# A change to a kernel

A Trainium2 kernel in raw Bass. Each change is traced through the code before it is run; then its result is given, and at the end why.

## The inputs

From the reference program:

~~~python
kernel_name = 'mk_gnn_preln_d2_gnn_r16_56b960'
~~~

The reference program's inputs, by name, type and shape:

~~~text
x: float32 [6250, 256]
src: int32 [100000]
dst: int32 [100000]
edge_weight1: float32 [100000, 1]
node_vec1: float32 [6250, 1]
L0_gnn_Wq: float32 [256, 256]
L0_gnn_bq: float32 [256]
L0_gnn_Wk: float32 [256, 256]
L0_gnn_bk: float32 [256]
L0_gnn_Wv: float32 [256, 256]
L0_gnn_bv: float32 [256]
L1_gnn_att_w1: float32 [513, 256]
L1_gnn_att_b1: float32 [256]
L1_gnn_att_w2: float32 [256, 1]
L1_gnn_att_b2: float32 [1]
L1_gnn_mlp_w1: float32 [256, 256]
L1_gnn_mlp_b1: float32 [256]
L1_gnn_mlp_w2: float32 [256, 256]
L1_gnn_mlp_b2: float32 [256]
~~~

## The kernel

This version passes the check below. Parts that the changes do not touch are left out, as marked.

~~~python
import itertools
import math
from contextlib import ExitStack
import concourse.bass as bass
from concourse import mybir
F32 = mybir.dt.float32
BF16 = mybir.dt.bfloat16
I32 = mybir.dt.int32
I16 = mybir.dt.int16
ALU = mybir.AluOpType
ACT = mybir.ActivationFunctionType
AX = mybir.AxisListType
P = 128
NODES, DIM, HEADS = 6250, 256, 8
DH = DIM // HEADS
EDGES = 100000
SPAN = 2
ROWS = P - 1
STRIPES = (slice(0, P - 16), slice(P - 16, ROWS))
NB = -(-NODES // ROWS)
NP_ = NB * ROWS
ET = -(-EDGES // (SPAN * P)) * SPAN
# ... lines 23 to 27 left out
AW = HEADS * HD
TW = DIM + 1
# ... lines 30 to 34 left out
G = 8
class Links:
    def __init__(self, eng, sem, base=0):
        self.eng, self.sem, self.base, self.n = eng, sem, base, 0
# ... lines 39 to 41 left out
    def wait(self, back=0):
        self.eng.wait_ge(self.sem, self.base + (self.n - back))
class Mem:
    pass
class Stage(ExitStack):
# ... lines 47 to 49 left out
    def sem(self, name):
        handle = self.enter_context(self.nc.semaphore(f"{self.tag}_{name}"))
        self.sems.append(handle)
        return handle
    def gather_sem(self, m, name):
        return m.ctx.enter_context(self.nc.semaphore(f"{self.tag}_{name}"))
    def close_stage(self):
        with self.nc.Block() as block:
            @block.gpsimd
            def _(pool):
# ... lines 60 to 67 left out
def consts(nc, m):
    with Stage(nc, "consts") as ctx:
        sem = ctx.sem
        pool_done, load_done = sem("const_pool"), sem("const_load")
        with nc.Block() as block:
            @block.gpsimd
            def _(pool):
# ... lines 75 to 87 left out
                pool.sem_inc(m.nothing, 1)
# ... lines 89 to 96 left out
RT = -(-ET // P)
# ... lines 98 to 100 left out
LOW, HIGH = 7, 17
LEVELS = range(LOW + 1, HIGH + 1)
# ... lines 103 to 110 left out
def fill_signs(nc, m, pool, put):
    ln = Links(pool, put)
    ln.mark(nc.gpsimd.memset(m.sign[:, :, :], 1.0))
    def fill(ap, value):
        ln.wait()
        pool.sem_inc(m.nothing, 1)
        ln.mark(nc.gpsimd.memset(ap, value))
    for level in LEVELS:
        row, size = m.sign[:, level - LOW - 1, :], 1 << (level - LOW)
        want = [turn_sign(level - 1, t) * turn_sign(level, t) for t in range(ET)]
        have = [1.0] * ET
        whole = ET // (2 * size)
# ... lines 123 to 126 left out
        odd = [t for t in range(ET) if want[t] != have[t]]
        for _, run in itertools.groupby(enumerate(odd), lambda it: (it[1] - it[0], want[it[1]])):
            run = [t for _, t in run]
            fill(row[:, run[0]:run[-1] + 1], want[run[0]])
    ln.wait()
# ... lines 132 to 137 stand in the diff
class Products:
    HALF = RB // 2
    STATS = ((0, 4), (4, 8), (8, 12), (12, 16), (16, 20), (20, 20), (20, 23), (23, 26), (26, 28), (28, 30))
    UNITS = 7
    def __init__(self, nc, m, ctx):
        sb = lambda n, s, d=F32: ctx.enter_context(nc.sbuf_tensor(f"qkv_{n}", s, d))
# ... lines 144 to 158 stand in the diff
            sem(n) for n in ("w_in", "vec_in", "split", "parts_out", "bias_in", "eps_in"))
        self.total_in, self.mean_in, self.squared, self.root_in, self.inverse, self.norm_in = (
            sem(n) for n in ("total_in", "mean_in", "squared", "root_in", "inverse", "norm_in"))
        self.normed, self.turned, self.evac, self.qv, self.k, self.qv_out, self.k_out = (
            sem(n) for n in ("normed", "turned", "evac", "qv", "k", "qv_out", "k_out"))
    def stat(self, g, j):
        return self.st[:, g % 2, j, :]
    def load(self, sp, g):
        if g >= 2:
            sp.wait_ge(self.turned, (g - 1) * RB)
        src = self.m.in_x.rearrange("(b p) d -> p b d", p=ROWS)[:, g * RB:(g + 1) * RB]
        for rows in STRIPES:
# ... lines 171 to 176 left out
    def store(self, sp, h):
        sp.wait_ge(self.qv_out, (h + 1) * self.HALF)
        to = self.m.d_qv.rearrange("(b p) d -> p b d", p=ROWS)[:, h * self.HALF:(h + 1) * self.HALF]
        for rows in STRIPES:
            sp.dma_start(to[rows], self.rows[rows, h % 2]).then_inc(self.rows_out[h % 2], 16)
    def sync_vectors(self, sp):
        m = self.m
        for n, b in enumerate((m.in_bq, m.in_bv, m.in_bk)):
            sp.dma_start(self.vec[32 * n:32 * n + 32, :], b.rearrange("(p c) -> p c", c=8)).then_inc(self.vec_in, 16)
    def sync_weights(self, sp):
        m = self.m
        for n, w in enumerate((m.in_wq, m.in_wv, m.in_wk)):
            sp.dma_start(self.wts[:, n], w.rearrange("(c p) n -> p c n", p=P)).then_inc(self.w_in, 16)
        sp.wait_ge(self.split, 7)
# ... lines 191 to 199 stand in the diff
        ln.mark(V.memset(self.ones3[:, :], 1.0))
        dve.wait_ge(self.vec_in, 48)
        ln.mark(V.tensor_copy(parts[:, 0, :], self.vec[:, :]))
        ln.wait()
        ln.mark(V.tensor_tensor(self.rest[:, :], self.vec[:, :], parts[:, 0, :], ALU.subtract))
        ln.wait()
        ln.mark(V.tensor_copy(parts[:, 1, :], self.rest[:, :]))
        ln.wait()
        ln.mark(V.tensor_tensor(self.rest[:, :], self.rest[:, :], parts[:, 1, :], ALU.subtract))
        ln.wait()
        ln.mark(V.tensor_copy(parts[:, 2, :], self.rest[:, :]))
        ln.wait()
        dve.sem_inc(self.split, 1)
# ... lines 213 to 218 left out
    def turn(self, pe, n):
# ... lines 220 to 225 left out
        last.then_inc(self.turned, 1)
# ... lines 227 to 232 left out
    def tensor(self, pe, count):
        for n in range(self.done, self.done + count):
# ... lines 235 to 244 left out
            if n:
                pe.wait_ge(self.k_out, n)
# ... lines 247 to 251 left out
    def stats(self, act, g, first, last):
        A, stat = self.nc.scalar, self.stat
        for s in range(first, last):
            kind, b = divmod(s, RB)
            row = self.x[:, g % 2, b, :]
            if kind == 0:
# ... lines 258 to 261 left out
                A.activation(self.junk[:, b % 2, :], row, ACT.Identity, accum_out=stat(g, 0)[:, b:b + 1]).then_inc(self.total_in, 1)
# ... lines 263 to 265 left out
            elif kind == 1:
# ... lines 267 to 272 left out
                if b == RB - 1:
                    act.wait_ge(self.eps_in, 1)
                    act.wait_ge(self.squared, (g + 1) * RB)
                    A.activation(stat(g, 3), stat(g, 2), ACT.Sqrt, scale=1.0 / DIM, bias=self.eps[:, 0:1]).then_inc(self.root_in, 1)
# ... lines 277 to 280 left out
    def evacuate(self, act, n):
        act.wait_ge(self.turned, n + 1)
        if n >= 4:
            act.wait_ge(self.k, n - 3)
        self.nc.scalar.copy(self.hT[:, n % 4].rearrange("p c n -> p (c n)"), self.pt[:, n % 2, 0:2 * P]).then_inc(self.evac, 1)
# ... lines 286 to 288 left out
    def scalar(self, act, count):
        A = self.nc.scalar
        for u in range(self.unit_at, self.unit_at + count):
# ... lines 292 to 300 left out
            elif part == 5:
                h, b = divmod(n, self.HALF)
                act.wait_ge(self.qv, n + 1)
                if b == 0 and h >= 2:
                    act.wait_ge(self.rows_out[h % 2], 32 * (h // 2))
                A.copy(self.rows[:, h % 2, b, :], self.pj[:, 0, :]).then_inc(self.qv_out, 1)
            else:
                act.wait_ge(self.k, n + 1)
                A.copy(self.m.keys[:, n * AW:n * AW + DIM], self.pj[:, 1, 0:DIM]).then_inc(self.k_out, 1)
        self.unit_at += count
        assert self.unit_at <= NB * self.UNITS
class Order:
    def __init__(self, nc, m, ctx, tag, key_in, other_in, weighed, e):
        sb = lambda n, s, d: ctx.enter_context(nc.sbuf_tensor(f"{tag}_{n}", s, d))
        sem = lambda n: ctx.sem(f"{tag}_{n}")
# ... lines 316 to 334 stand in the diff
ACT_ROWS = (2, 2, 1, 2, 3, 2, 0)
ACT_COLS_FULL = (2, 2, 2, 1, 0, 2)
FINISH_AT = {1: 1, 2: 2, 5: 3, 7: 4, 9: 5}
def sort_both(nc, m, by_dst, by_src):
    with Stage(nc, "sorts") as ctx:
        sb = lambda n, s, d: ctx.enter_context(nc.sbuf_tensor(f"sort_{n}", s, d))
        pb = lambda n, s: ctx.enter_context(nc.psum_tensor(f"sort_{n}", s, F32))
        sem = ctx.sem
        guest = Products(nc, m, ctx)
        D = Order(nc, m, ctx, "by_dst", m.in_dst, m.in_src, False, by_dst)
        S = Order(nc, m, ctx, "by_src", m.in_src, m.in_dst, True, by_src)
        SC, N = steps_cols(SPAN), steps_cols(SPAN) * P * SPAN * P
        row_i = sb("row_i", [P, 2, RT, P], I32)
        kr = [sb(f"kr{n}", [P, RT * P], F32) for n in range(2)]
        kc = [sb(f"kc{n}", [P, WIDE], F32) for n in range(2)]
# ... lines 350 to 358 stand in the diff
        scol_dst = sb("scol", [P, SC * P * SPAN * 2], I32)
        scol_src = guest.x.rearrange("p n b d -> p (n b d)")[:, 0:SC * P * SPAN * 3].bitcast(I32)
        pk, pw = pb("pk", [P, 2, 512]), pb("pw", [P, 2, 512])
        ps = pw
        put, signed, made, w_zeroed = sem("put"), sem("signed"), sem("made"), sem("w_zeroed")
        END = N_SUB % 2
        FIRST = LOW * (LOW + 1) // 2
        HALVES = ((0, 4), (4, RT))
        halves_done = []
        rows = lambda ap: ap.rearrange("p (j e) -> p j e", e=P)
# ... lines 369 to 371 left out
        with nc.Block() as block:
            @block.sync
            def _(sp):
                def load(o):
                    sp.wait_ge(o.zeroed, 1)
                    for n, src in enumerate((o.key_in, o.other_in)):
                        sp.dma_start(row_i[:, n, 0:FULL, :], src[0:FULL * P, :].rearrange("(j t) e -> t j e", t=P)).then_inc(o.loaded, 16)
                        sp.dma_start(row_i[0:ET - FULL * P, n, FULL, :], src[FULL * P:ET, :]).then_inc(o.loaded, 16)
                def load_weights():
                    sp.wait_ge(w_zeroed, 1)
                    sp.dma_start(rows(wr[0][:, :])[:, 0:FULL, :], m.in_w[0:FULL * P, :].rearrange("(j t) e -> t j e", t=P)).then_inc(S.loaded, 16)
                    sp.dma_start(rows(wr[0][:, :])[0:ET - FULL * P, FULL, :], m.in_w[FULL * P:ET, :]).then_inc(S.loaded, 16)
                def store_sorted(o):
                    sp.wait_ge(o.listed, 1)
                    for n, sorted_ in enumerate((kr[END], wr[END])[0:o.W]):
                        bits = rows(sorted_[:, :]).bitcast(I32)
                        sp.dma_start(o.e.rec[0:FULL * P, n].rearrange("(j t) e -> t j e", t=P), bits[:, 0:FULL, :]).then_inc(o.stored, 16)
                        sp.dma_start(o.e.rec[FULL * P:ET, n], bits[0:ET - FULL * P, FULL, :]).then_inc(o.stored, 16)
                def store_offsets(o):
                    sp.wait_ge(o.ready, 3)
                    sp.dma_start(o.e.off.rearrange("o (j s) -> (o j) s", s=P), o.offT[:, :]).then_inc(o.lines_out, 16)
                    sp.dma_start(o.e.blk[0:1, 1:].rearrange("o (j s) -> (o j) s", s=P), o.blkT[:, :]).then_inc(o.lines_out, 16)
                    sp.dma_start(o.e.blk[0:1, 0:1], m.minus[0:1, 0:1]).then_inc(o.lines_out, 16)
                def store_cols(o):
                    sp.wait_ge(o.spread_out, SPAN * (1 + o.W))
                    sp.dma_start(o.e.cols, scol_of(o)).then_inc(o.lines_out, 16)
# ... lines 398 to 411 left out
                sp.wait_ge(D.cut, 1)
                sp.dma_start(D.e.marks[0:1, P:P + N].rearrange("o (j s x) -> s (o j) x", s=P, x=SPAN * P),
                             part[:, 0].rearrange("s j i e -> s j (i e)")).then_inc(D.lk_out, 16)
                sp.dma_start(D.e.marks[0:1, P - 1:P], m.minus[0:1, 0:1]).then_inc(D.lk_out, 16)
                sp.dma_start(D.e.marks[0:1, P + N:P + N + 1], m.minus[0:1, 0:1]).then_inc(D.lk_out, 16)
                sp.wait_ge(D.lk_out, 48)
                for n, first in enumerate((P - 1, P + SPAN * P)):
                    ends = D.e.marks[0:1, first:first + N].rearrange("o (j s x) -> s (o j) x", s=P, x=SPAN * P)
                    sp.dma_start(D.edge[:, n, :], ends[:, :, 0], allow_slow_non_contiguous=True).then_inc(D.edge_in, 16)
                store_cols(D)
                sp.wait_ge(D.penned, 1)
                sp.dma_start(D.e.pens.rearrange("(j s i) n -> s j (i n)", s=P, i=SPAN), D.pens.rearrange("s j i n -> s j (i n)")).then_inc(D.lines_out, 16)
                guest.store(sp, 3)
                guest.store(sp, 4)
                guest.load(sp, 4)
                for h in range(5, NB // guest.HALF - 1):
# ... lines 428 to 433 stand in the diff
                             S.near_no.rearrange("s j i e -> s j (i e)")).then_inc(S.lk_out, 16)
                for j in range(SC):
# ... lines 436 to 445 stand in the diff
                ln_of = {D: Links(dve, D.dv), S: Links(dve, S.dv)}
                lw = Links(dve, S.wv)
                sm_of = {o: Small(dve, V, ln) for o, ln in ln_of.items()}
                V.memset(row_i[:, :, FULL, :], 0).then_inc(D.zeroed, 1)
                V.memset(wr[0][:, FULL * P:RT * P], 0.0).then_inc(w_zeroed, 1)
                for t in kc:
                    ln_of[D].mark(V.memset(t[:, ET:WIDE], BIG))
                for t in wc:
                    ln_of[S].mark(V.memset(t[:, ET:WIDE], 0.0))
                V.memset(guest.eps[:, :], 1e-5).then_inc(guest.eps_in, 1)
# ... lines 456 to 472 left out
                def network(o, between):
# ... lines 474 to 494 left out
                    def in_halves(t, end):
# ... lines 496 to 498 left out
                        done = []
# ... lines 500 to 525 left out
                    for level in LEVELS:
                        b = at[0] % 2
                        if o.weighed:
                            ln.wait()
                            dve.sem_inc(o.k_ready, 1)
# ... lines 531 to 559 left out
                def finish(o, step):
                    ln, sm, stp, blk_i = ln_of[o], sm_of[o], o.stp, o.blk_i
                    tile, block, lift, off = (stp[:, j, 0:SC] for j in range(4))
                    got, scol = got_of(o), scol_of(o)
# ... lines 564 to 668 left out
            def _(pe):
                T = nc.tensor
                def turn(o, n):
                    to_cols = n % 2 == 0
                    done = FIRST + sum(level - LOW for level in LEVELS[0:(n + 1) // 2]) + LOW * (n // 2)
# ... lines 674 to 693 left out
                def offsets(o):
                    pe.wait_ge(o.placed, 1)
                    T.transpose(ps[0:SC, 0, 0:P], o.stp[:, 3, 0:SC], m.ident[:, :])
                    T.transpose(ps[0:SC, 0, P:2 * P], o.stp[:, 1, 0:SC], m.ident[:, :]).then_inc(o.summed, 1)
                def turn_parts(o, to, rows_of):
                    for i in range(SPAN):
# ... lines 700 to 702 left out
                        last.then_inc(o.turned, 1)
                def all_parts(o):
# ... lines 705 to 708 left out
                    if o.weighed:
                        pe.wait_ge(guest.qv_out, NB)
                        pe.wait_ge(guest.k_out, NB)
# ... lines 712 to 728 left out
            def _(act):
# ... lines 730 to 763 left out
                assert s == N_SUB and guest.unit_at == NB * guest.UNITS
            @block.gpsimd
            def _(pool):
                fill_signs(nc, m, pool, put)
                pool.sem_inc(signed, 1)
                for o in (D, S):
                    pool.wait_ge(o.stored, 32 * o.W)
                    pool.wait_ge(o.ready, 2)
                    pool.sem_inc(m.nothing, 1)
                    for j in range(SC):
# ... lines 774 to 779 stand in the diff
    return psum.rearrange("p b n -> p (b n)")[:, i * 512:i * 512 + SC * P]
def arcosh(nc, ops, ask_sqrt, ask_ln, t, w):
    z, a, r, ln1, q, q2, s = w[1:8]
    ops.ts(a, t, 1.0, None, ALU.subtract)
# ... lines 784 to 804 left out
        self.eng, self.ns, self.ln = eng, ns, ln
# ... lines 806 to 817 left out
def mid_stage(nc, m):
    with Stage(nc, "mid") as ctx:
        sb = lambda n, s, d=F32: ctx.enter_context(nc.sbuf_tensor(f"mid_{n}", s, d))
        pb = lambda n, s: ctx.enter_context(nc.psum_tensor(f"mid_{n}", s, F32))
        sem = ctx.sem
        HALF = RB // 2
        wts, bias = sb("wts", [P, 2, 2, DIM]), sb("bias", [P, DIM])
        hT = sb("hT", [P, 4, 2, P])
# ... lines 826 to 831 left out
        junk, junk2 = sb("junk", [P, 2, DIM], BF16), sb("junk2", [P, 2, DIM], BF16)
# ... lines 833 to 836 left out
        (w_in, blank, x_in, x_used, dv, x1_out, centered, spread_in, var_in, root_in, norm_in, normed, tabled, m_in, ask, answer,
         share_in, turned, evac, proj, c_out, b_out, cleared) = (sem(n) for n in (
             "w_in", "blank", "x_in", "x_used", "dve", "x1_out", "centered", "spread_in", "var_in", "root_in", "norm_in", "normed",
             "tabled", "m_in", "ask", "answer", "share_in", "turned", "evac", "proj", "c_out", "b_out", "cleared"))
        bt_out, hm_out = [sem(f"bt_out{n}") for n in range(2)], [sem(f"hm_out{n}") for n in range(2)]
# ... lines 842 to 844 left out
        exists = lambda g: 0 <= g < ROUNDS
# ... lines 846 to 848 left out
        with nc.Block() as block:
            @block.sync
            def _(sp):
                for n in range(2):
                    sp.dma_start(wts[:, n], m.in_aw1[n * DIM:(n + 1) * DIM, :].rearrange("(c p) n -> p c n", p=P)).then_inc(w_in, 16)
                sp.dma_start(bias[:, :], m.in_ab1.unsqueeze(0).to_broadcast([P, DIM])).then_inc(w_in, 16)
# ... lines 855 to 883 left out
            def _(dve):
# ... lines 885 to 1015 left out
            def _(act):
# ... lines 1017 to 1093 left out
            def _(pe):
# ... lines 1095 to 1118 left out
def fin_stage(nc, m):
    with Stage(nc, "fin") as ctx:
        sb = lambda n, s, d=F32: ctx.enter_context(nc.sbuf_tensor(f"fin_{n}", s, d))
        pb = lambda n, s: ctx.enter_context(nc.psum_tensor(f"fin_{n}", s, F32))
        sem = ctx.sem
        HALF = RB // 2
        wts = sb("wts", [P, 2, 2, DIM])
        vec, rest = sb("vec", [64, 8]), sb("rest", [64, 8])
        parts = sb("parts", [64, 3, 8], BF16)
        bias = sb("bias", [3, 2 * DIM], BF16)
        ones3 = sb("ones3", [3, P], BF16)
        hT, sT = sb("hT", [P, 4, 2, P]), sb("sT", [P, 4, 2, P])
# ... lines 1131 to 1134 left out
        junk, junk_o, junk_y = (sb(n, [P, 2, DIM], BF16) for n in ("junk", "junk_o", "junk_y"))
# ... lines 1136 to 1158 left out
        with nc.Block() as block:
            @block.sync
            def _(sp):
# ... lines 1162 to 1193 left out
            def _(dve):
# ... lines 1195 to 1325 left out
            def _(act):
# ... lines 1327 to 1397 left out
            def _(pe):
# ... lines 1399 to 1401 left out
                def turn(n, rows, pt_half, turned, evac):
# ... lines 1403 to 1406 left out
                    last.then_inc(turned, 1)
# ... lines 1408 to 1412 left out
                for p in range(NB + 6):
                    if p < NB:
                        pe.wait_ge(xc_in, p // HALF + 1)
# ... lines 1416 to 1432 left out
class Starts:
    def __init__(self, eng, tag, off, top, most=G):
        self.eng, self.off, self.top = eng, off, top
        self.regs = [eng.alloc_register(name=f"{tag}_start{j}") for j in range(most)]
    def fetch(self, at, n):
        self.eng.load(self.regs[0:n], self.off[0:1, bass.ds(at, n)])
# ... lines 1439 to 1443 left out
SUPER = ET // SPAN + NB - 1
SG = G // SPAN
WSTEPS = P // HEADS
WG = WSTEPS // G
WINDOWS = SUPER * SPAN // WSTEPS
AGROUPS = WINDOWS * WG
RING = 5
LAG = WG + 1
BODY = RING * WG
AROUNDS = AGROUPS // BODY
assert ET % SPAN == 0 and WINDOWS * WSTEPS == SUPER * SPAN and AROUNDS * BODY == AGROUPS and WG == 2
class Turn:
    def __init__(self, i, h):
        self.i, self.h = i, h
        self.static = isinstance(i, int)
    def plus(self, d):
        q, h = divmod(self.h + d, BODY)
        return Turn(self.i + q if q else self.i, h)
    def exists(self):
        return not self.static or 0 <= self.n < AGROUPS
    @property
    def n(self):
        return self.i * BODY + self.h
    @property
    def window(self):
        return self.i * (BODY // WG) + self.h // WG
    @property
    def slot(self):
        return self.h % RING
    @property
    def wslot(self):
        return self.h // WG
    def turns(self, places):
        return self.i * (BODY // places) + self.h // places + 1
def each_turn(eng, period, extra):
# ... lines 1479 to 1483 left out
    for h in range(BODY):
        period(Turn(AROUNDS - 1, h))
    for h in range(extra):
        period(Turn(AROUNDS, h))
def attention(nc, m, edges):
    with Stage(nc, "at") as ctx:
        sb = lambda n, s, d=F32: ctx.enter_context(nc.sbuf_tensor(f"at_{n}", s, d))
        pb = lambda n, s: ctx.enter_context(nc.psum_tensor(f"at_{n}", s, F32))
        sem = ctx.sem
        SLOT = G * 2 * DIM
        spare = [m.low[:, n * SLOT:(n + 1) * SLOT] for n in range(3)] + [m.tab_c[:, n * SLOT:(n + 1) * SLOT] for n in range(2)]
        ring = [t.rearrange("p (k c) -> p k c", c=2 * DIM) for t in spare]
# ... lines 1496 to 1502 stand in the diff
        pw = sb("pw", [P, BODY // WG, WSTEPS, HEADS])
        pens = sb("pens", [P, BODY // WG, PEN])
        off = sb("off", [1, SUPER], I16)
        blk = sb("blk", [P, 1 + SUPER])
        keep = sb("keep", [P, SUPER])
        sel, selT, pick = sb("sel", [P, HEADS]), sb("selT", [HEADS, WSTEPS, HEADS]), sb("pick", [P, WSTEPS])
        ends = sb("ends", [P, 2, WSTEPS])
        breaks = sb("breaks", [HEADS, BODY // WG, WSTEPS, 2])
# ... lines 1511 to 1514 left out
        fac = sb("fac", [P, HEADS])
        junk = sb("junk", [P, 2, WSTEPS])
        kx = pb("kx", [P, 4, 512])
        out = pb("out", [P, 2, 512])
# ... lines 1519 to 1527 stand in the diff
             "ended", "m1_in", "carried", "m2_in", "came_in", "topped", "cleared", "readied", "taken", "t2_in", "m3_in", "far_rows",
             "far_cols", "p_in", "fac_in", "rescaled"))
        def window_of(t):
            if t.h % WG:
                return None
            w = t.plus(-WG)
            return w if w.exists() else None
        with nc.Block() as block:
            @block.sync
            def _(sp):
# ... lines 1538 to 1551 stand in the diff
                    if t.h % WG == 0:
                        if t.plus(-BODY).exists():
                            sp.wait_ge(readied, t.plus(-BODY).window * 3 + 3)
                        sp.dma_start(pens[:, t.wslot, :],
# ... lines 1556 to 1567 stand in the diff
                        if k % (G // 2) == 0 and t.plus(-RING).exists():
                            pool.wait_ge(weighed, 2 * t.plus(-RING).n + 1 + k // (G // 2))
# ... lines 1570 to 1575 stand in the diff
                TE = nc.tensor
                pe.wait_ge(c_in, 32)
                pe.wait_ge(made, 7)
                starts = Starts(pe, "at_pe", off, (NB - 1) * AW, 2)
                def near(t, p):
                    if not t.exists():
                        return
                    if p % 2 == 0:
                        starts.fetch(t.n * SG + p, 2)
# ... lines 1585 to 1594 left out
                def sums(t, p):
# ... lines 1596 to 1600 left out
                    if p % 2 == 0:
                        pe.wait_ge(weighed, 2 * t.n + p // 2 + 1)
# ... lines 1603 to 1645 left out
            def _(act):
# ... lines 1647 to 1655 left out
                def hot_rows(t):
                    if not t.exists():
                        return
                    act.wait_ge(col_in[t.h], (t.i + 1) * 16)
# ... lines 1660 to 1692 left out
            def _(dve):
# ... lines 1694 to 1734 left out
                def score(t, half):
# ... lines 1736 to 1742 left out
                    V.tensor_reduce(sc[:, k0:k0 + G // 2, :].rearrange("p k h -> p (k h)"), prod[:, k, :].rearrange("p k (h d) -> p (k h) d", d=DH),
                                    axis=AX.X, op=ALU.add).then_inc(scored, 1)
# ... lines 1745 to 1809 left out
class PoolSmall(Small):
# ... lines 1811 to 1813 left out
    def do(self, ins):
        self.ln.mark(ins)
        self.ln.wait()
        self.eng.sem_inc(self.m.nothing, 1)
XB = DIM + 2
XW = XB + DIM
def messages(nc, m, edges):
    with Stage(nc, "ms") as ctx:
        sb = lambda n, s, d=F32: ctx.enter_context(nc.sbuf_tensor(f"ms_{n}", s, d))
        pb = lambda n, s: ctx.enter_context(nc.psum_tensor(f"ms_{n}", s, F32))
        sem = ctx.sem
        PAIRS, DSLOT, LATE = 10, G * TW, WG + 2
        far = m.area[:, 0:PAIRS * SPAN * XW].rearrange("p (k c) -> p k c", c=XW)
        rest = [PAIRS * SPAN * XW]
# ... lines 1828 to 1834 left out
        WSLOTS = BODY // WG
# ... lines 1836 to 1839 left out
        off = rest_of_area(SUPER // 2)[0:1].bitcast(I16)
        SQ, AL, FARM = (given[:, v] for v in range(3))
        DD, Q, E, A, R, ROOT, U, NN, EX, Z, LN, S, OWN = (work[:, v, :] for v in range(13))
        T, DEN, FLAG = Q, DD, U
        hotT = sb("hotT", [P, 2, G * P])
        near_no = sb("near_no", [P, 2, G * P], I16)
# ... lines 1846 to 1852 stand in the diff
        near_c = pb("near_c", [P, 2, 512])
        out = pb("out", [P, 2, 512])
        no_in, point_in = [sem(f"no_in{h}") for h in range(2)], [sem(f"point_in{h}") for h in range(2)]
        col_in = [sem(f"col_in{h}") for h in range(BODY)]
        got = [ctx.gather_sem(m, f"got{h}") for h in range(PAIRS)]
        (c_in, made, hotT_in, near_in, apart, copied, squared, v_in, silu_in, al_in, dv, ab_in, root_in, nn_in, norm_in, ex_in, z_in, ln_in,
         rden_in, a_in, pl, c_ready, weighted, out_in, summed) = (sem(n) for n in (
             "c_in", "made", "hotT_in", "near_in", "apart", "copied", "squared", "v_in", "silu_in", "al_in", "dve", "ab_in", "root_in", "nn_in",
# ... lines 1861 to 1874 left out
        def got_rows(eng, t, p):
            uses = t.i * (BODY * SG // PAIRS) + (t.h * SG + p) // PAIRS + 1
            eng.wait_ge(got[far_slot(t, p)], uses * (16 * SPAN))
        with nc.Block() as block:
            @block.sync
            def _(sp):
                def fetch_col(t):
                    if not t.exists():
                        return
                    old = t.plus(-BODY)
                    if old.exists():
                        sp.wait_ge(weighted, old.n * G + G)
                    sp.dma_start(col[:, t.h, :, :], edges.cols[:, bass.ds(t.n * G, G), :]).then_inc(col_in[t.h], 16)
                def fetch_near(t):
                    if not t.exists():
                        return
                    for rows in STRIPES:
                        sp.dma_start(near_no[rows, t.h % 2, :],
                                     edges.lk[:, bass.ds(t.n * (G * P), G * P)].to_broadcast([rows.stop - rows.start, G * P])).then_inc(no_in[t.h % 2], 16)
                def fetch(t):
                    fetch_col(t.plus(4))
                    sp.wait_ge(hotT_in, t.n + 1)
                    fetch_near(t.plus(2))
                    sp.dma_start(hotT[ROWS:P, t.h % 2, :], edges.w[0:1, bass.ds(t.n * (G * P), G * P)]).then_inc(point_in[t.h % 2], 16)
# ... lines 1899 to 1901 left out
                sp.dma_start(off, edges.off[0:1, 0:SUPER]).then_inc(c_in, 16)
                sp.dma_start(blk, edges.blk[0:1, 0:1 + SUPER].to_broadcast([P, 1 + SUPER])).then_inc(c_in, 16)
                sp.dma_start(r_aw2, m.in_aw2.rearrange("n o -> o n").to_broadcast([P, DIM])).then_inc(c_in, 16)
                sp.dma_start(nb2[:, :], m.in_ab2.unsqueeze(0).to_broadcast([P, 1])).then_inc(c_in, 16)
                sp.dma_start(m.tab_c[ROWS:P].rearrange("o (b d) -> o b d", d=TW)[:, :, 0:DIM],
                             m.in_aw1[2 * DIM:2 * DIM + 1, :].unsqueeze(1).to_broadcast([1, NB, DIM])).then_inc(c_in, 16)
# ... lines 1908 to 1911 left out
            def _(pool):
                GP = nc.gpsimd
                PER = 10
                def reach(sem, value):
                    pool.wait_ge(sem, value)
                    pool.sem_inc(m.nothing, 1)
                def gather(t, p, k):
# ... lines 1919 to 1926 left out
                    pool.indirect_dma_start(out=far_rows(t, p)[:, k, :], out_offset=None, in_=m.d_xr,
                                            in_offset=bass.IndirectOffsetOnAxis(ap=col[:, t.h, SPAN * p + k, 0:1], axis=0)).then_inc(got[far_slot(t, p)], 16)
# ... lines 1929 to 1931 left out
                def finish_and_gather(w, t):
# ... lines 1933 to 1935 left out
                    def settle():
                        ln.wait()
                        pool.sem_inc(m.nothing, 1)
# ... lines 1939 to 1984 left out
            def _(pe):
# ... lines 1986 to 2036 left out
            def _(act):
# ... lines 2038 to 2093 left out
            def _(dve):
# ... lines 2095 to 2186 left out
                def period(t):
                    w, old = window_of(t), t.plus(-LATE)
                    for p in range(SG):
# ... lines 2190 to 2195 left out
                        done, q = pair_before(old, p, 2)
# ... lines 2197 to 2206 left out
                dve.wait_ge(c_in, 80)
                V.tensor_tensor(keep[:, :], blk[:, 1:1 + SUPER], blk[:, 0:SUPER], ALU.is_equal).then_inc(made, 1)
                V.tensor_scalar(nb2[:, :], nb2[:, :], -1.0, None, ALU.mult).then_inc(made, 1)
                V.memset(m.acc_l1[:, 0:TW], 0.0).then_inc(made, 1)
# ... lines 2211 to 2218 left out
def program(nc, ins, out):
# ... lines 2220 to 2223 left out
    with ExitStack() as ctx:
        sb = lambda n, s, d=F32: ctx.enter_context(nc.sbuf_tensor(n, s, d))
        m.ctx = ctx
        dr = lambda n, s, d=F32: nc.dram_tensor(n, s, d).ap()
        m.ramp, m.lane = sb("ramp", [P, P]), sb("lane", [P, 1])
        m.step_no = sb("step_no", [P, SCOL])
        m.minus, m.minus_lane = sb("minus", [P, 1]), sb("minus_lane", [P, 1])
        m.ones, m.ident, m.neg_ln2 = sb("ones", [P, P]), sb("ident", [P, P]), sb("neg_ln2", [P, 1])
        m.nothing = ctx.enter_context(nc.semaphore("nothing"))
        m.d_qv, m.d_x1, m.d_xr = dr("d_qv", (NP_, 2 * DIM)), dr("d_x1", (NP_, DIM)), dr("d_xr", (NP_, XW))
        m.d_bias = dr("d_bias", (3, 3 * DIM), BF16)
        TAB, AREA = NB * TW, (NB + 1) * AW
# ... lines 2236 to 2245 stand in the diff
                e.stride = stride
                e.rec = dr(f"{tag}_rec", (ET, W, P), I32)
                e.cols, e.off = dr(f"{tag}_edge_cols", (P, steps * span, 1 + W), I32), dr(f"{tag}_block_at", (1, steps), I16)
                e.blk = dr(f"{tag}_block", (1, 1 + steps))
                if weighed:
                    e.lk = dr(f"{tag}_near", (1, steps * span * P), I16)
                    e.w = dr(f"{tag}_weights", (1, steps * span * P))
                else:
                    e.marks = dr(f"{tag}_marks", (1, P + steps * span * P + span * P))
                    e.lk = e.marks[:, P:]
                    e.pens = dr(f"{tag}_penalties", (steps * span, PEN))
            sort_both(nc, m, by_dst, by_src)
        m.low, m.tab_c = sb("low", [P, TW + TAB]), sb("tab_c", [P, TAB])
        m.acc_l1, m.tab_a = m.low[:, 0:TAB], m.low[:, TW:TW + TAB]
        attention(nc, m, by_dst)
        mid_stage(nc, m)
        messages(nc, m, by_src)
        fin_stage(nc, m)
def kernel(**inputs):
    import numpy as _np
    import concourse.bacc as _bacc
# ... lines 2267 to 2281 left out
    for i, (shape, dtype) in enumerate(_OUTS):
# ... lines 2283 to 2287 left out
~~~

## The check

Each version is built for the chip and then run in the instruction-level simulator with its race detector on. The run must end, and the outputs must be finite and agree with the reference within bounds. A version can fail by a data race, a semaphore race, a deadlock, NaN or inf, wrong values, a read of memory that it has not written, or a refusal by the build. The simulator fills memory that was never written with NaN and refuses most reads of bytes that still belong to an earlier tile. The race detector takes semaphore waits and drains, with what follows from them, as order. Queue order serves between TensorE's matmuls and transposes, except in the row-tile case below; on another engine it does not order a compute instruction's write after an earlier compute instruction's read, whatever the distance. It also counts as data races, when nothing orders them, two engines on one PSUM bank and 32-partition quadrant, reads included; two matmuls from different row tiles of one tiling mode into one bank and quadrant; and two Pool instructions in which different Q7 cores both read or both write the same 16 partitions, the cores being counted from each operand's start partition. A wait on an engine's compute instruction covers its earlier compute instructions. Most reads of SBUF or PSUM bytes last written under another tensor's name are refused, padding included.

## Change 1, to the kernel above

~~~diff
--- before.py
+++ after.py
@@ -132,6 +132,7 @@
 PEN = P + 4
 def steps_cols(span):
     return -(-(ET // span + NB - 1) // P)
+PRE, FIRST_SLOT = 3, G * 2 * DIM
 RB = 10
 ROUNDS = NB // RB
 assert ROUNDS * RB == NB
@@ -144,15 +145,24 @@
         pb = lambda n, s: ctx.enter_context(nc.psum_tensor(f"qkv_{n}", s, F32))
         sem = ctx.sem
         self.nc, self.m, self.done, self.unit_at = nc, m, 0, 0
-        self.wts = sb("wts", [P, 3, 2, DIM])
-        self.vec, self.rest = sb("vec", [96, 8]), sb("rest", [96, 8])
-        self.parts, self.bias3, self.ones3 = sb("parts", [96, 3, 8], BF16), sb("bias3", [3, 3 * DIM], BF16), sb("ones3", [3, P], BF16)
-        self.x = sb("x", [P, 2, RB, DIM])
-        self.rows = sb("rows", [P, 2, self.HALF, 2 * DIM])
-        self.hT = sb("hT", [P, 4, 2, P])
+        slots, at = m.first_slots, [m.sign_words]
+        def take(n):
+            at[0] += n
+            return slots[:, at[0] - n:at[0]]
+        self.vec, self.rest = take(8)[0:96, :], take(8)[0:96, :]
+        self.parts = take(12)[0:96, :].bitcast(BF16).rearrange("p (n c) -> p n c", c=8)
+        self.ones3 = take(P // 2)[0:3, :].bitcast(BF16)
+        self.eps, m.odd, m.lane_i = take(1), take(1), take(1).bitcast(I32)
+        assert at[0] <= FIRST_SLOT
+        at[0] = FIRST_SLOT
+        self.rows = take(2 * self.HALF * 2 * DIM).rearrange("p (n b d) -> p n b d", n=2, b=self.HALF)
+        self.wts = take(3 * 2 * DIM).rearrange("p (w c n) -> p w c n", w=3, c=2)
+        self.hT = take(4 * 2 * P).rearrange("p (n c e) -> p n c e", n=4, c=2)
+        self.junk, self.junk2 = (take(DIM).bitcast(BF16).rearrange("p (n d) -> p n d", d=DIM) for _ in range(2))
+        assert at[0] <= slots.shape[1]
+        self.x = m.first_x
+        self.bias3 = sb("bias3", [3, 3 * DIM], BF16)
         self.st = sb("st", [P, 2, 6, RB])
-        self.eps = sb("eps", [P, 1])
-        self.junk, self.junk2 = sb("junk", [P, 2, DIM], BF16), sb("junk2", [P, 2, DIM], BF16)
         self.pt, self.pj = pb("pt", [P, 2, 512]), pb("pj", [P, 2, 512])
         self.x_in, self.rows_out = [sem(f"x_in{n}") for n in range(2)], [sem(f"rows_out{n}") for n in range(2)]
         self.w_in, self.vec_in, self.split, self.parts_out, self.bias_in, self.eps_in = (
@@ -191,9 +201,9 @@
         sp.dma_start(m.d_bias.rearrange("n (p c) -> p n c", c=8), self.parts[:, :, :]).then_inc(self.parts_out, 16)
         sp.wait_ge(self.parts_out, 16)
         sp.dma_start(self.bias3[:, :], m.d_bias).then_inc(self.bias_in, 16)
-    def all_stored(self, sp):
+    def all_stored(self, eng):
         for n in range(2):
-            sp.wait_ge(self.rows_out[n], 32 * (NB // RB))
+            eng.wait_ge(self.rows_out[n], 32 * (NB // RB))
     def split_bias(self, dve):
         V, parts = self.nc.vector, self.parts
         ln = Links(dve, self.split)
@@ -316,19 +326,23 @@
         self.key_in, self.other_in, self.weighed, self.e = key_in, other_in, weighed, e
         self.W = 2 if weighed else 1
         SC = steps_cols(SPAN)
-        self.blkT, self.offT = sb("blkT", [SC, P], F32), sb("offT", [SC, P], I16)
+        if weighed:
+            self.blkT, self.offT = m.late_blk[0:SC, :], m.late_off[0:SC, :]
+        else:
+            self.blkT, self.offT = sb("blkT", [SC, P], F32), sb("offT", [SC, P], I16)
         self.blk_i, self.stp, self.tile_i = sb("blk_i", [P, RT], I32), sb("stp", [P, 6, RT], F32), sb("tile_i", [P, SC], I32)
         (self.zeroed, self.loaded, self.dv, self.k_ready, self.k_turned, self.listed, self.stored, self.ready, self.summed, self.cut,
-         self.turned, self.spread_out, self.lines_out, self.lk_out, self.placed) = (sem(n) for n in (
+         self.turned, self.spread_out, self.placed) = (sem(n) for n in (
              "zeroed", "loaded", "dve", "k_ready", "k_turned", "listed", "stored", "ready", "summed", "cut", "turned", "spread_out",
-             "lines_out", "lk_out", "placed"))
+             "placed"))
         self.got_in = ctx.gather_sem(m, f"{tag}_got_in")
         if weighed:
-            self.near_no = sb("near_no", [P, SC, SPAN, P], I16)
+            self.lines_out, self.lk_out = m.late_lines, m.late_near
+            self.near_no = m.late_no
             self.wv, self.w_copied, self.w_moved, self.w_turned = (sem(n) for n in ("dve_w", "w_copied", "w_moved", "w_turned"))
         else:
             self.edge, self.pens = sb("edge", [P, 2, SC], F32), sb("pens", [P, SC, SPAN, PEN], F32)
-            self.edge_in, self.penned = sem("edge_in"), sem("penned")
+            self.edge_in, self.penned, self.lines_out, self.lk_out = (sem(n) for n in ("edge_in", "penned", "lines_out", "lk_out"))
 DST_COLS, DST_ROWS = (0, 0, 1, 1, 1, 1, 1, 1, 1, 1), 1
 SRC_FIRST, SRC_COLS, SRC_ROWS = (1, 6), (0, 0, 0, 0, 0, 1, 1, 1, 1, 1), 2
 ACT_FIRST = (1, 1, 1, 1, 1, 0, 2, 2, 2, 1, 0, 0, 2, 3, 2, 2, 3, 2, 2, 3, 2, 2, 3, 2, 2, 3, 2, 2)
@@ -350,9 +364,9 @@
         wr = [sb(f"wr{n}", [P, RT * P], F32) for n in range(2)]
         wc = [sb(f"wc{n}", [P, WIDE], F32) for n in range(2)]
         mask = sb("mask", [P, 2, WIDE // 2], I32)
-        lane_i = sb("lane", [P, 1], I32)
+        lane_i = m.lane_i
         junk = sb("junk", [P, ET // SPAN], F32)
-        got_all = sb("got", [P, SC * SPAN * 2 * P], I32)
+        got_all = m.late_got
         part_i = sb("part_i", [P, 2, SC, SPAN, P], I32)
         spread = part_i.rearrange("p n j i e -> p (n j i e)")[:, 0:RT * P].bitcast(F32).rearrange("p (j e) -> p j e", e=P)
         part = sb("part", [P, 2, SC, SPAN, P], F32)
@@ -428,6 +442,9 @@
                     guest.store(sp, h)
                 store_sorted(S)
                 guest.store(sp, NB // guest.HALF - 1)
+                sp.wait_ge(D.lines_out, 16 * 5)
+                for h in range(PRE):
+                    sp.dma_start(m.at_col[:, h, :, :], D.e.cols[:, h * G:(h + 1) * G, :]).then_inc(m.at_col_in[h], 16)
                 store_offsets(S)
                 sp.wait_ge(S.cut, 1)
                 sp.dma_start(S.e.lk.rearrange("o (j s x) -> s (o j) x", s=P, x=SPAN * P),
@@ -436,10 +453,6 @@
                     sp.dma_start(S.e.w[0:1, j * SPAN * P * P:(j + 1) * SPAN * P * P].rearrange("o (s i n) -> s (o i) n", i=SPAN, n=P),
                                  got_of(S)[:, j, :, 1, :].bitcast(F32)).then_inc(S.lines_out, 16)
                 store_cols(S)
-                guest.all_stored(sp)
-                sp.wait_ge(S.lk_out, 16)
-                sp.wait_ge(D.lines_out, 16 * 5)
-                sp.wait_ge(S.lines_out, 16 * (4 + SC))
             @block.vector
             def _(dve):
                 V = nc.vector
@@ -774,6 +787,15 @@
                         pool.indirect_dma_start(out=got_of(o)[:, j].rearrange("p i w e -> p (i w e)"), out_offset=None,
                                                 in_=o.e.rec.rearrange("(u i) w e -> u (i w e)", i=SPAN),
                                                 in_offset=bass.IndirectOffsetOnAxis(ap=o.tile_i[:, j:j + 1], axis=0)).then_inc(o.got_in, 16)
+                pool.wait_ge(guest.k_out, NB)
+                guest.all_stored(pool)
+                for h in range(PRE):
+                    pool.wait_ge(m.at_col_in[h], 16)
+                    pool.sem_inc(m.nothing, 1)
+                    for k in range(G):
+                        at = h * FIRST_SLOT + k * 2 * DIM
+                        pool.indirect_dma_start(out=m.first_slots[:, at:at + 2 * DIM], out_offset=None, in_=m.d_qv,
+                                                in_offset=bass.IndirectOffsetOnAxis(ap=m.at_col[:, h, k, 0:1], axis=0)).then_inc(m.at_got[h], 16)
 def sub_of(level, done):
     return LOW * (LOW + 1) // 2 + sum(k for k in LEVELS if k < level) + level - LOW + done
 def place(psum, span, i, SC):
@@ -1496,7 +1518,7 @@
         hotT = m.tab_c[:, 2 * SLOT:2 * SLOT + 2 * G * P].rearrange("p (t n) -> p t n", t=2)
         prod = m.tab_c[:, 2 * SLOT + 2 * G * P:2 * SLOT + 2 * G * P + G * DIM].rearrange("p (k d) -> p k d", d=DIM)
         COLS = BODY
-        col = sb("col", [P, COLS, G, 2], I32)
+        col = m.at_col
         hot = sb("hot", [P, 2, G, P])
         pv = sb("pv", [P, 2, G, HEADS, HD])
         sc = sb("sc", [P, WSTEPS, HEADS])
@@ -1519,9 +1541,9 @@
         pT = pb("pT", [P, 512])
         ps = pb("ps", [P, 512])
         bc_in = [sem(f"bc_in{h}") for h in range(2)]
-        col_in = [sem(f"col_in{h}") for h in range(COLS)]
+        col_in = m.at_col_in
         pen_in = [sem(f"pen_in{h}") for h in range(BODY // WG)]
-        got = [ctx.gather_sem(m, f"got{h}") for h in range(RING)]
+        got = m.at_got
         (c_in, made, hotT_in, hot_in, z_in, kx_in, mixed, scored, weighed, out_in, summed, t1_in, ran, ended, m1_in, carried, m2_in,
          came_in, topped, cleared, readied, taken, t2_in, m3_in, far_rows, far_cols, p_in, fac_in, rescaled) = (sem(n) for n in (
              "c_in", "made", "hotT_in", "hot_in", "z_in", "kx_in", "mixed", "scored", "weighed", "out_in", "summed", "t1_in", "ran",
@@ -1538,14 +1560,14 @@
                 sp.dma_start(off[:, :], edges.off[0:1, 0:SUPER]).then_inc(c_in, 16)
                 sp.dma_start(blk[:, :], edges.blk[0:1, 0:1 + SUPER].to_broadcast([P, 1 + SUPER])).then_inc(c_in, 16)
                 def fetch_col(t):
-                    if not t.exists():
+                    if not t.exists() or t.static and t.n < PRE:
                         return
                     if t.plus(-COLS).exists():
                         sp.wait_ge(hot_in, t.plus(-COLS).n + 1)
                         sp.wait_ge(weighed, 2 * t.plus(-COLS).n + 2)
                     sp.dma_start(col[:, t.h, :, :], edges.cols[:, bass.ds(t.n * G, G), :]).then_inc(col_in[t.h], 16)
                 def fetch(t):
-                    fetch_col(t.plus(2))
+                    fetch_col(t.plus(PRE + 1))
                     if t.plus(-2).exists():
                         sp.wait_ge(kx_in, t.plus(-2).n * SG + SG)
                     sp.dma_start(hotT[:, t.h % 2, :], edges.lk[:, bass.ds(t.n * (G * P), G * P)].to_broadcast([P, G * P])).then_inc(bc_in[t.h % 2], 16)
@@ -1556,12 +1578,13 @@
                                      edges.pens[bass.ds(t.window * WSTEPS, WSTEPS), :].unsqueeze(1).to_broadcast([WSTEPS, HEADS, PEN])).then_inc(pen_in[t.wslot], 16)
                         sp.dma_start(breaks[:, t.wslot, :, :],
                                      edges.pens[bass.ds(t.window * WSTEPS, WSTEPS), P + 1:P + 3].unsqueeze(0).to_broadcast([HEADS, WSTEPS, 2])).then_inc(pen_in[t.wslot], 16)
-                fetch_col(Turn(0, 0))
-                fetch_col(Turn(0, 1))
+                fetch_col(Turn(0, PRE))
                 each_turn(sp, fetch, 0)
             @block.gpsimd
             def _(pool):
                 def gather_rows(t):
+                    if t.static and t.n < PRE:
+                        return
                     pool.wait_ge(col_in[t.h], (t.i + 1) * 16)
                     pool.sem_inc(m.nothing, 1)
                     for k in range(G):
@@ -1570,6 +1593,8 @@
                             pool.sem_inc(m.nothing, 1)
                         pool.indirect_dma_start(out=ring[t.slot][:, k, :], out_offset=None, in_=m.d_qv,
                                                 in_offset=bass.IndirectOffsetOnAxis(ap=col[:, t.h, k, 0:1], axis=0)).then_inc(got[t.slot], 16)
+                pool.wait_ge(m.late_near, 16)
+                pool.wait_ge(m.late_lines, 16 * (4 + steps_cols(SPAN)))
                 each_turn(pool, gather_rows, 0)
             @block.tensor
             def _(pe):
@@ -1846,7 +1871,7 @@
         hot = sb("hot", [P, G, P])
         blk = hot.rearrange("p k n -> p (k n)")[:, 0:1 + SUPER]
         keep = sb("keep", [P, SUPER])
-        col = sb("col", [P, BODY, G, 3], I32)
+        col = m.ms_col
         nb2 = sb("nb2", [P, 1])
         junk = sb("junk", [P, 2, DIM], BF16)
         near_a = pb("near_a", [P, 4, 512])
@@ -2236,10 +2261,21 @@
         m.area = sb("area", [P, AREA])
         m.acc_l0, m.keys = m.area[:, 0:NB * AW], m.area[:, AW:AREA]
         m.kept_h0, m.kept_mink = m.area[:, AREA - 2 * NB:AREA - NB], m.area[:, AREA - NB:AREA]
+        m.ms_col = sb("col", [P, BODY, G, 3], I32)
+        m.at_col = m.ms_col.rearrange("p t k n -> p (t k n)")[:, 0:BODY * G * 2].rearrange("p (t k n) -> p t k n", k=G, n=2)
+        m.at_col_in = [ctx.enter_context(nc.semaphore(f"at_col_in{h}")) for h in range(BODY)]
+        m.at_got = [ctx.enter_context(nc.semaphore(f"at_got{h}")) for h in range(RING)]
+        m.late_lines, m.late_near = ctx.enter_context(nc.semaphore("late_lines")), ctx.enter_context(nc.semaphore("late_near"))
         by_dst, by_src = Mem(), Mem()
         with ExitStack() as early:
             sb_early = lambda n, s, d=F32: early.enter_context(nc.sbuf_tensor(n, s, d))
-            m.sign, m.odd = sb_early("sign", [P, len(LEVELS), ET], BF16), sb_early("odd", [P, 1])
+            SC = steps_cols(SPAN)
+            m.first_slots = sb_early("first_slots", [P, PRE * FIRST_SLOT])
+            m.sign_words = len(LEVELS) * ET // 2
+            m.sign = m.first_slots[:, 0:m.sign_words].bitcast(BF16).rearrange("p (l t) -> p l t", t=ET)
+            m.first_x = sb_early("first_x", [P, 2, RB, DIM])
+            m.late_got, m.late_no = sb_early("late_got", [P, SC * SPAN * 2 * P], I32), sb_early("late_no", [P, SC, SPAN, P], I16)
+            m.late_blk, m.late_off = sb_early("late_blk", [SC, P]), sb_early("late_off", [SC, P], I16)
             consts(nc, m)
             for tag, e, weighed, span, stride in (("by_dst", by_dst, False, SPAN, AW), ("by_src", by_src, True, SPAN, TW)):
                 W, steps = 2 if weighed else 1, steps_cols(span) * P
~~~

### Trace

1. The hunks, in order.
 - `PRE, FIRST_SLOT = 3, G * 2 * DIM` is added.
 - `Products` takes vec, rest, parts, ones3, eps, odd, lane_i, rows, wts, hT and the junks out of `m.first_slots`; x becomes `m.first_x`.
 - `all_stored` takes an engine.
 - The weighed `Order` uses `m.late_blk`, `m.late_off`, `m.late_no`, `m.late_lines`, `m.late_near`.
 - `lane_i` and `got_all` become shared views.
 - Sync in the sorts loads three column groups into `m.at_col` and loses its final waits.
 - Pool in the sorts issues 24 gathers into `m.first_slots`, counted on `m.at_got`.
 - Attention uses `m.at_col`, `m.at_col_in`, `m.at_got`, skips turns 0 to 2, fetches columns four ahead, and Pool waits on the two late semaphores.
 - Messages uses `m.ms_col`. `program` allocates all of it.

2. Constants: NB = ceil(6250/127) = 50, ET = 391*2 = 782, RT = 7, SC = ceil((391+49)/128) = 4, ten levels, SUPER = 440, SLOT = FIRST_SLOT = 4096 words. Does the carving fit? Sign is 10*782/2 = 3910 words; the small takes are 8+8+12+64+1+1+1 = 95, giving 4005 <= 4096. Then rows 2*5*512 = 5120, wts 1536, hT 1024, junks 512. 4096+8192 = 12288 = 3*4096, exactly the shape. Both asserts hold. bf16 views: ones3 64 words = 128 elements; parts 12 words = 3*8; each junk 256 words = 2*256. Every view starts on a whole word and is legal.

3. Is `m.odd` set before use? It is now assigned in `Products.__init__`, after `consts`. The omitted lines of `consts` and the lines that fill odd and lane_i are left out, so nothing is decided there. The eps memset to `guest.eps` is printed and still precedes `eps_in`.

4. Does the prefetch overwrite live data? Pool has passed `pool.wait_ge(o.stored, 32 * o.W)` for S. That store follows `S.listed`, after the S network, the user of the signs. `guest.k_out` at NB = 50 means the last k matmul and its copy are done, so wts and hT have been read, and the earlier ACT instructions, junk writes included, are covered. `rows_out` must reach 32*(50/10) = 160: ten halves, five per parity, two stripes of 16, so 5*32 = 160. Rows and the `d_qv` stores are closed. DVE uses of odd or junk2 on omitted lines cannot be checked.

5. Are the columns in DRAM before `m.at_col` is loaded? D's lines_out: `store_offsets` three, `store_cols` one, pens one, 5*16 = 80 = `16 * 5`. SP waits for it, then each load adds 16 to `at_col_in[h]`, and Pool waits 16 each. Pool's gathers are ordered after them. SP does not wait on these gathers, so no cycle arises.

6. Semaphore trips in attention. Turn 0: both `fetch_col` and `gather_rows` skip it; `at_col_in[0]` is already 16 and a consumer waits (0+1)*16. Turn 3: `fetch_col(Turn(0, PRE))` adds 16 to number 3. Period 0 fetches turn 4. Period 6 fetches turn 10, h = 0, after `hot_in` 1 and `weighed` 2, then raises the count to 32, matching (1+1)*16. At t = 46 it fetches turn 50, waiting for turn 40. `at_got[0..2]` receive 8*16 from the sorts and later turns add the same. Turn 5 waits for `weighed` of turn 0 before refilling slot 0. The outer-context semaphores are not in the stage's `sems`. Counts are consistent.

7. What of S's outgoing DMAs once the final waits are gone? Late words: first_slots 0..12288, first_x to 17408, late_got (4*2*2*128 = 2048) to 19456, late_no (512) to 19968, late_blk to 20096, late_off to 20160. After `early` closes, low takes 13107 words, and tab_c starts about there if the stack allocator reuses the addresses. Ring slot 3 is about 13107..17203, slot 4 is about 17203..21299, hotT starts at about 21299. So every late source, and scol_src in the first 3072 words of first_x, lies under slots 3 and 4 or the unused end of low. Pool waits `late_near` 16 (one DMA) and `late_lines` 16*(4+4) = 128 (offsets 3, weights 4, columns 1 = 8 DMAs) before its first gather there. That race closes.

8. Columns under a shared name: `m.at_col` is a view of `m.ms_col`, 160 of 240 words, alive across both stages. Writer and reader share tensor `col`, so no ownership question arises. Persistent growth is 960 bytes and the attention stage loses its own 640; the other moved buffers were already in the sorts. A full space sum cannot be formed.

9. Under which name are the gathered rows written and read? The writer in the sorts is `out=m.first_slots[:, at:at + 2 * DIM]`, for h = 0, 1, 2. `m.first_slots` is `sb_early("first_slots", ...)`, freed when `early` exits. Then `m.low, m.tab_c = sb("low", ...)` creates a new tensor, and attention has `spare = [m.low[:, n * SLOT:(n + 1) * SLOT] for n in range(3)]`, from which `ring` is built. Turn 0 scores and sums from ring[0], that is, from tensor `low`.

10. Does anything write slots 0 to 2 as `low` before that read? `gather_rows` returns when `t.static and t.n < PRE`, so turns 0, 1 and 2 are never gathered as `ring[...]`. The first gather into `m.low` is turn 5 into slot 0, which waits on `weighed` of turn 0, after the read. No printed line makes `m.low` the same tensor as `m.first_slots`; address equality is all that connects them. The check refuses most reads of bytes last written under another tensor's name. The first use of ring[0] meets that on every schedule. If the addresses differed, it would read other bytes and be refused as well.

11. Weighing: the counts, carving, and deferred waits all close on printed lines. The certain fault is the handover of three ring slots from `first_slots` to `low`. Odd and lane_i stay on omitted lines and rank below it. The forecast is a refused read of bytes that belong to another tensor, at attention's first turn.

Verdict before the run: it reads memory that it has not written, or goes out of bounds (chance of passing: 10 in 100).

### Result

The version read memory that it had not written, or went out of bounds.

~~~text
RuntimeError: Attempt to read data for sbuf tensor low (id: 48) accessed memory that's potentially conflicting with
  - first_slots (line 2271, 
~~~

## Trying a fix

Steps 9 and 10 already found this fault. The message's reader is tensor `low` (id 48), from which ring slots 0 to 2 are cut; its conflicting owner is `first_slots`, at line 2271, the early tensor that the 24 gathers write. The message is cut after that line number.

~~~diff
--- before.py
+++ after.py
@@ -154,4 +154,5 @@
         self.ones3 = take(P // 2)[0:3, :].bitcast(BF16)
         self.eps, m.odd, m.lane_i = take(1), take(1), take(1).bitcast(I32)
+        m.early_off = take(P // 2).bitcast(I16)
         assert at[0] <= FIRST_SLOT
         at[0] = FIRST_SLOT
@@ -330,6 +331,6 @@
             self.blkT, self.offT = m.late_blk[0:SC, :], m.late_off[0:SC, :]
         else:
-            self.blkT, self.offT = sb("blkT", [SC, P], F32), sb("offT", [SC, P], I16)
-        self.blk_i, self.stp, self.tile_i = sb("blk_i", [P, RT], I32), sb("stp", [P, 6, RT], F32), sb("tile_i", [P, SC], I32)
+            self.blkT, self.offT = sb("blkT", [SC, P], F32), m.early_off[0:SC, :]
+        self.blk_i, self.stp, self.tile_i = sb("blk_i", [P, RT], I32), m.early_stp[1 if weighed else 0], sb("tile_i", [P, SC], I32)
         (self.zeroed, self.loaded, self.dv, self.k_ready, self.k_turned, self.listed, self.stored, self.ready, self.summed, self.cut,
          self.turned, self.spread_out, self.placed) = (sem(n) for n in (
@@ -2268,13 +2269,21 @@
         m.late_lines, m.late_near = ctx.enter_context(nc.semaphore("late_lines")), ctx.enter_context(nc.semaphore("late_near"))
         by_dst, by_src = Mem(), Mem()
+        m.low = sb("low", [P, TW + TAB])
         with ExitStack() as early:
             sb_early = lambda n, s, d=F32: early.enter_context(nc.sbuf_tensor(n, s, d))
             SC = steps_cols(SPAN)
-            m.first_slots = sb_early("first_slots", [P, PRE * FIRST_SLOT])
+            m.first_slots = m.low[:, 0:PRE * FIRST_SLOT]
+            tail = [PRE * FIRST_SLOT]
+            def take_tail(n):
+                tail[0] += n
+                assert tail[0] <= TW + TAB
+                return m.low[:, tail[0] - n:tail[0]]
             m.sign_words = len(LEVELS) * ET // 2
             m.sign = m.first_slots[:, 0:m.sign_words].bitcast(BF16).rearrange("p (l t) -> p l t", t=ET)
             m.first_x = sb_early("first_x", [P, 2, RB, DIM])
-            m.late_got, m.late_no = sb_early("late_got", [P, SC * SPAN * 2 * P], I32), sb_early("late_no", [P, SC, SPAN, P], I16)
-            m.late_blk, m.late_off = sb_early("late_blk", [SC, P]), sb_early("late_off", [SC, P], I16)
+            m.late_got = sb_early("late_got", [P, SC * SPAN * 2 * P], I32)
+            m.late_no = take_tail(SC * SPAN * P // 2).bitcast(I16).rearrange("p (j i e) -> p j i e", j=SC, i=SPAN)
+            m.late_blk, m.late_off = take_tail(P), take_tail(P // 2).bitcast(I16)
+            m.early_stp = [take_tail(6 * RT).rearrange("p (j t) -> p j t", t=RT) for _ in range(2)]
             consts(nc, m)
             for tag, e, weighed, span, stride in (("by_dst", by_dst, False, SPAN, AW), ("by_src", by_src, True, SPAN, TW)):
@@ -2292,5 +2301,5 @@
                     e.pens = dr(f"{tag}_penalties", (steps * span, PEN))
             sort_both(nc, m, by_dst, by_src)
-        m.low, m.tab_c = sb("low", [P, TW + TAB]), sb("tab_c", [P, TAB])
+        m.tab_c = sb("tab_c", [P, TAB])
         m.acc_l1, m.tab_a = m.low[:, 0:TAB], m.low[:, TW:TW + TAB]
         attention(nc, m, by_dst)
~~~

The early gathers and ring slots 0 to 2 now share tensor `low`. Its 819 words beyond 12288 would swell the sorts, so 788 hold `late_no`, `late_blk`, `late_off` and both `stp`, while D's `offT` takes 64 of slot 0's 91 spare words: 33 fewer in total. D's `lines_out` reaches 80 before that slot is refilled. `late_got` and `first_x` stay under slots 3 and 4. Risks are omitted late readers of `odd` or `lane_i`, and view handling. Chance of passing: 72 in 100.

The patched version passed the check.

The run bears out the handover fault: with `low` allocated before `early`, the patched version, not run on a chip, passes. The patch cures it, since writer and reader are one allocation, and keeps all 24 early gathers. It adds no wait. It gives up the separate homes of `late_no`, `late_blk`, `late_off`, both `stp` and D's `offT`; whether those moves were needed for space was not tested alone. No printed line shows another such handover.

## Why change 1 failed

The check's stated rule decides: most reads of bytes last written under another tensor's name are refused, and by the message this one was. In the passing kernel `gather_rows` filled every slot under the ring's own names, within attention, so the rule was met.

Once the early rows are written through a view of `m.low`, writer and reader are one tensor, and their equal address no longer depends on the allocator.

A chip keeps no tensor names. If stack allocation gives both tensors of the failing version the same base, which is likely but not printed, the `m.at_got` counts order correct data and only the checker objects.

The trace in hindsight. Step 9 decided it, and step 10 completed it; both hold. Recounts agree: 3910 + 95 = 4005 words, 12288 in all, `low` 13107 words, 5*32 = 160 for stored rows, and 8 late DMAs for 128.

Step 7 rested on an assumed stack layout, and step 6 on the left-out loop of `each_turn`. Steps 3 and 4 left the uses of `odd` open. The message confirms that `low` and `first_slots` overlap, but not that their bases are equal. The patched version keeps the carving of `odd` and `lane_i`, the prefetch and the removal of the sorts' final waits, so its pass also settles, for this check, the doubts about them as they stand there. It does not test step 7's layout, since the patch moved `late_no`, `late_blk` and `late_off` into `low` and allocated `low` ahead of the other early tensors.

To carry over. When a prefetch moves into an earlier stage, check that the tensor it writes is the same allocation that the later stage reads, and not merely a freed tensor expected at the same address.
